# A change to a kernel

A Trainium2 kernel in raw Bass. Each change is traced through the code before it is run; then its result is given, and at the end why.

## The reference

~~~python
import numpy as np
import jax
import jax.numpy as jnp
def _softmax(x, axis=-1):
    return jax.nn.softmax(x, axis=axis)
def _gelu(x):
    return jax.nn.gelu(x, approximate=True)
def _silu(x):
    return jax.nn.silu(x)
def _sigmoid(x):
    return jax.nn.sigmoid(x)
def _layernorm(x, axis=-1, eps=1e-05):
    m = jnp.mean(x, axis=axis, keepdims=True)
    v = jnp.var(x, axis=axis, keepdims=True)
    return (x - m) / jnp.sqrt(v + eps)
def _scatter_add(tgt, idx, src, axis=0):
    return tgt.at[idx].add(src)
def _segment_sum(src, seg, n):
    return jax.ops.segment_sum(src, seg, n)
kernel_name = 'mk_gnn_ffn_d1_gnn_r8_d2da37'
def setup_inputs(seed: int=0):
    np.random.seed(seed)
    _w = jnp.asarray
    def _rec_inputs():
        import jax
        import jax.numpy as jnp
        _gk = jax.random.key(seed)
        x = -0.0003713 + 1 * jax.random.normal(jax.random.fold_in(_gk, 1), (6250, 256), jnp.float32)
        src = jax.random.randint(jax.random.fold_in(_gk, 2), (200000,), 0, 6250, jnp.int32)
        dst = jnp.minimum((6250 * jax.random.uniform(jax.random.fold_in(_gk, 3), (200000,)) ** 2.0).astype(jnp.int32), 49999)
        _o = jnp.argsort(dst, stable=True)
        src = src[_o]
        dst = dst[_o]
        return (x, src, dst)
    x, src, dst = _rec_inputs()
    def _L0_gnn_setup():
        import jax, jax.numpy as jnp
        import numpy as np
        N_NODES = 6250
        def _gcn_norm(edge_index, num_nodes):
            src, dst = (edge_index[0], edge_index[1])
            loop = jnp.arange(num_nodes, dtype=src.dtype)
            src = jnp.concatenate([src, loop])
            dst = jnp.concatenate([dst, loop])
            deg = jax.ops.segment_sum(jnp.ones_like(dst, dtype=jnp.float32), dst, num_segments=num_nodes)
            dinv = jax.lax.rsqrt(deg)
            norm = dinv[src] * dinv[dst]
            return (src, dst, norm)
        def _gcn_conv(x, W, b, src, dst, norm, num_nodes):
            h = x @ W
            msg = h[src] * norm[:, None]
            agg = jax.ops.segment_sum(msg, dst, num_segments=num_nodes)
            return agg + b
        key = jax.random.key(seed)
        ks = jax.random.split(key, 8)
        in_dim, hidden_dim, out_dim = (256, 256, 256)
        x = jax.random.normal(ks[0], (N_NODES, in_dim), dtype=jnp.float32)
        edge_index = jax.random.randint(ks[1], (2, 200000), 0, N_NODES, dtype=jnp.int32)
        def glorot(k, fan_in, fan_out):
            s = jnp.sqrt(6.0 / (fan_in + fan_out)).astype(jnp.float32)
            return jax.random.uniform(k, (fan_in, fan_out), jnp.float32, -s, s)
        return {'x': x, 'W1': glorot(ks[2], in_dim, hidden_dim), 'b1': jnp.zeros((hidden_dim,), jnp.float32), 'W2': glorot(ks[3], hidden_dim, hidden_dim), 'b2': jnp.zeros((hidden_dim,), jnp.float32), 'W3': glorot(ks[4], hidden_dim, out_dim), 'b3': jnp.zeros((out_dim,), jnp.float32), 'edge_index': edge_index}
    _L0_gnn_all = _L0_gnn_setup()
    _L0_gnn_in = {k: v for k, v in _L0_gnn_all.items() if k in ('W1', 'b1', 'W2', 'b2', 'W3', 'b3')}
    del _L0_gnn_all
    def _L0_ffn_setup():
        import jax, jax.numpy as jnp
        import numpy as np
        B, S, D = (8, 512, 256)
        H = 4 * D
        CAPACITY = 0.5
        key = jax.random.key(seed)
        ks = jax.random.split(key, 6)
        x = jax.random.normal(ks[0], (B, S, D), dtype=jnp.float32)
        attention_mask = jnp.zeros((B, 1, 1, S), dtype=jnp.float32)
        wr = jax.random.normal(ks[1], (D, 1), dtype=jnp.float32) * 0.02
        br = jnp.zeros((1,), dtype=jnp.float32)
        w1 = jax.random.normal(ks[2], (D, H), dtype=jnp.float32) * 0.02
        b1 = jnp.zeros((H,), dtype=jnp.float32)
        w2 = jax.random.normal(ks[3], (H, D), dtype=jnp.float32) * 0.02
        b2 = jnp.zeros((D,), dtype=jnp.float32)
        return {'x': x, 'attention_mask': attention_mask, 'wr': wr, 'br': br, 'w1': w1, 'b1': b1, 'w2': w2, 'b2': b2}
    _L0_ffn_all = _L0_ffn_setup()
    _L0_ffn_in = {k: v for k, v in _L0_ffn_all.items() if k in ('attention_mask', 'wr', 'br', 'w1', 'b1', 'w2', 'b2')}
    del _L0_ffn_all
    return {'x': x, 'src': src, 'dst': dst, 'L0_gnn_W1': _L0_gnn_in['W1'], 'L0_gnn_b1': _L0_gnn_in['b1'], 'L0_gnn_W2': _L0_gnn_in['W2'], 'L0_gnn_b2': _L0_gnn_in['b2'], 'L0_gnn_W3': _L0_gnn_in['W3'], 'L0_gnn_b3': _L0_gnn_in['b3'], 'L0_ffn_attention_mask': _L0_ffn_in['attention_mask'], 'L0_ffn_wr': _L0_ffn_in['wr'], 'L0_ffn_br': _L0_ffn_in['br'], 'L0_ffn_w1': _L0_ffn_in['w1'], 'L0_ffn_b1': _L0_ffn_in['b1'], 'L0_ffn_w2': _L0_ffn_in['w2'], 'L0_ffn_b2': _L0_ffn_in['b2']}
def reference(x, src, dst, L0_gnn_W1, L0_gnn_b1, L0_gnn_W2, L0_gnn_b2, L0_gnn_W3, L0_gnn_b3, L0_ffn_attention_mask, L0_ffn_wr, L0_ffn_br, L0_ffn_w1, L0_ffn_b1, L0_ffn_w2, L0_ffn_b2):
    import jax
    import jax.numpy as jnp
    def _L0_gnn_ref(x, W1, b1, W2, b2, W3, b3, edge_index):
        import jax, jax.numpy as jnp
        import numpy as np
        N_NODES = 6250
        def _gcn_norm(edge_index, num_nodes):
            src, dst = (edge_index[0], edge_index[1])
            loop = jnp.arange(num_nodes, dtype=src.dtype)
            src = jnp.concatenate([src, loop])
            dst = jnp.concatenate([dst, loop])
            deg = jax.ops.segment_sum(jnp.ones_like(dst, dtype=jnp.float32), dst, num_segments=num_nodes)
            dinv = jax.lax.rsqrt(deg)
            norm = dinv[src] * dinv[dst]
            return (src, dst, norm)
        def _gcn_conv(x, W, b, src, dst, norm, num_nodes):
            h = x @ W
            msg = h[src] * norm[:, None]
            agg = jax.ops.segment_sum(msg, dst, num_segments=num_nodes)
            return agg + b
        num_nodes = x.shape[0]
        src, dst, norm = _gcn_norm(edge_index, num_nodes)
        h = jax.nn.relu(_gcn_conv(x, W1, b1, src, dst, norm, num_nodes))
        h = jax.nn.relu(_gcn_conv(h, W2, b2, src, dst, norm, num_nodes))
        return _gcn_conv(h, W3, b3, src, dst, norm, num_nodes)
    def _L0_ffn_ref(x, attention_mask, wr, br, w1, b1, w2, b2):
        import jax, jax.numpy as jnp
        import numpy as np
        B, S, D = (8, 512, 256)
        H = 4 * D
        CAPACITY = 0.5
        b, s, d = x.shape
        weights = (jnp.einsum('bsd,do->bso', x, wr) + br)[..., 0]
        k = max(1, int(CAPACITY * s))
        kk = k - 1 if k > 1 else 1
        _, idx = jax.lax.top_k(weights, k)
        sel_idx = idx[:, :kk]
        sel = jnp.take_along_axis(x, sel_idx[:, :, None], axis=1)
        h = jax.nn.gelu(jnp.einsum('bkd,dh->bkh', sel, w1) + b1)
        y = jnp.einsum('bkh,hd->bkd', h, w2) + b2
        w_sel = jnp.take_along_axis(weights, sel_idx, axis=1)
        y = y * w_sel[..., None]
        batch_idx = jnp.arange(b)[:, None]
        processed = jnp.zeros_like(x).at[batch_idx, sel_idx].set(y)
        return processed + x
    edge_index = jnp.stack([src, dst])
    x = x + _L0_gnn_ref(_layernorm(x, axis=-1), L0_gnn_W1, L0_gnn_b1, L0_gnn_W2, L0_gnn_b2, L0_gnn_W3, L0_gnn_b3, edge_index)
    x = x + _L0_ffn_ref(_layernorm(x, axis=-1)[None], L0_ffn_attention_mask, L0_ffn_wr, L0_ffn_br, L0_ffn_w1, L0_ffn_b1, L0_ffn_w2, L0_ffn_b2)[0]
    return x
_drawn_inputs = setup_inputs
def setup_inputs(seed=0):
    import zlib
    import numpy as np
    out = dict(_drawn_inputs(seed))
    spreads = {'L0_gnn_b1': (0.0, 0.288),
     'L0_gnn_b2': (0.0, 0.1),
     'L0_gnn_b3': (0.0, 0.1),
     'L0_ffn_b1': (0.0, 0.8),
     'L0_ffn_b2': (0.0, 0.733)}
    factors = {'L0_gnn_W1': 7.881, 'L0_ffn_wr': 3.912, 'L0_ffn_w1': 4.614, 'L0_ffn_w2': 4.286}
    for name, (base, spread) in spreads.items():
        noise = np.random.default_rng([zlib.crc32(name.encode()), seed]).standard_normal(out[name].shape)
        drawn = base * np.exp(spread * noise) if base else spread * noise
        out[name] = jnp.asarray(drawn.astype(out[name].dtype))
    for name, factor in factors.items():
        out[name] = (out[name] * factor).astype(out[name].dtype)
    return out
~~~

## The kernel

This version passes the check below. Parts that the changes do not touch are left out, as marked.

~~~python
from contextlib import ExitStack
import math
import numpy as np
import concourse.bass as bass
from concourse import mybir
ALU = mybir.AluOpType
ACT = mybir.ActivationFunctionType
AX = mybir.AxisListType
F32 = mybir.dt.float32
F16 = mybir.dt.float16
I32 = mybir.dt.int32
RED = bass.bass_isa.ReduceOp
P = 128
# ... lines 14 to 16 left out
TILES = -(-N // P)
# ... lines 18 to 26 left out
TD, GATHERED = max(DENSE), min(DENSE)
TWICE = TD - GATHERED
TS = TILES - GATHERED
W = 4
WC = W * TILES
# ... lines 32 to 37 left out
WIDTH_OF = [min((4, 3), key=lambda w: steps_of(t, w) * (400 + TILES * w)) for t in range(TD)]
BASE = [P * t + i for t in range(TD) for i in range(0, P, WIDTH_OF[t])]
WIDTH = [min(WIDTH_OF[t], P - i) for t in range(TD) for i in range(0, P, WIDTH_OF[t])]
QUOTA = [quota(P * t + i, WIDTH_OF[t]) for t in range(TD) for i in range(0, P, WIDTH_OF[t])]
# ... lines 42 to 44 left out
WIDTH += [0] + [P] * TS
QUOTA += [0] + [quota(P * (GATHERED + i), P) for i in range(TS)]
WN = len(BASE)
# ... lines 48 to 50 left out
CHD = -(-DSTEPS // P)
# ... lines 52 to 54 left out
SBASE = CHD * P
FIRST = [sum(QUOTA[:w]) if w < SPARSE0 else SBASE + sum(QUOTA[SPARSE0:w]) for w in range(WNS + 1)]
SFIRST = [sum(QUOTA[SPARSE0:SPARSE0 + i]) for i in range(TS + 1)]
WINDOW_OF = {FIRST[w] + i: w for w in range(WN) for i in range(QUOTA[w])}
# ... lines 59 to 73 left out
PICK_SIZE = P * (WCOLS + 1) + SBASE + SSTEPS
SPANS = [(c, k) for c in range(CH) for k in range(WCOLS)
         if any(WINDOW_OF.get(s, -1) // P == k for s in range(c * P, c * P + P))]
TILE_SPANS = [(c, t) for c in range(CHD) for t in range(TD)
              if any(WINDOW_OF[s] in range(TILE_WINDOW[t], TILE_WINDOW[t + 1]) for s in range(c * P, min(c * P + P, DSTEPS)))]
# ... lines 79 to 94 left out
RING = 8
# ... lines 96 to 102 left out
KC = 7
# ... lines 104 to 135 left out
ORDERS = [sorted(range(TILES), key=lambda t: max(n for n, u in enumerate(s) if u[0] == t)) for s in SEQUENCES]
# ... lines 137 to 222 left out
def bank_table():
    banks, before, last, d = [], [], {}, 0
    for q in sorted(range(len(Q)), key=START.__getitem__):
# ... lines 226 to 232 left out
        before.append((q, last.get(b, -1)))
# ... lines 234 to 250 left out
def build(nc, x, x_turned, dst_rows, dst_over, dst_last, edges, gw, gb, wr, br, w1, b1, w2, b2, out):
    ctx = ExitStack()
    with ctx:
        def sb(name, shape, dt=F32):
            return ctx.enter_context(nc.sbuf_tensor(name, shape, dt))
        pair_dram = nc.dram_tensor("pair_dram", (NP, 2 * D), F32, kind="Internal").ap()
        space = {"a": sb("space_a", [P, TILES * D]), "b": sb("space_b", [P, TILES * D]),
                 "ring": sb("space_ring", [P, ASLOTS * TILES * P // 2]),
                 "tables": sb("space_tables", [P, max(SBASE + SBASE // 2 + RING * (WC + P),
                                               TILES * P // 2 + (KC + 3) * D)]),
                 "rows": sb("space_rows", [P, GR * D]), "work": sb("space_work", [P, 6 * D])}
        ones = sb("ones", [P, P])
        route = sb("route", [P, TILES])
        small, smalli = sb("small", [P, 24]), sb("smalli", [P, 8], I32)
        b1_sb, br_b = sb("b1_sb", [P, HM]), sb("br_b", [P, 1])
# ... lines 266 to 270 left out
def graph(nc, ctx, space, gathered_in, ones, route, small, smalli, b1_sb, br_b, x, x_turned, dst_rows, dst_over, dst_last, edges, gw, gb, wr, br, b1, b2, pair_dram):
    def sb(name, shape, dt=F32):
        return ctx.enter_context(nc.sbuf_tensor(name, shape, dt))
# ... lines 274 to 277 left out
    area_a, area_b, area_r, area_t, area_g, area_w = (space[n][:] for n in ("a", "b", "ring", "tables", "rows", "work"))
    adj = dram("adj", (TD, P, TILES * P), F16)
# ... lines 280 to 282 left out
    row_dram = [dram(f"row_dram{l}", (NP, 2 * D), F16) for l in range(3)]
    over = area_a[:, 0:ET + 1]
    last = area_a[:, ET + 1:ET + 1 + ETILES]
    at = ET + 1 + ETILES
    lesser = [area_t[:, ET + i * ETILES:ET + (i + 1) * ETILES] for i in range(2)]
# ... lines 288 to 291 left out
    ge = area_a[:, 0:(W + 1) * SBASE // 2].bitcast(F16).rearrange("p (r s) -> p r s", r=W + 1)
    at = (W + 1) * SBASE // 2
    DEG0 = SFIRST[TWICE]
    DEGS = SSTEPS - DEG0
    high16 = area_a[:, at:at + DEGS * 8].bitcast(F16).rearrange("p (s n) -> p s n", n=16)
    low8 = area_a[:, at + DEGS * 8:at + DEGS * 12].bitcast(F16).rearrange("p (s n) -> p s n", n=8)
    at += DEGS * 12
    tile_hot = area_a[:, at:at + len(TILE_SPANS) * (P + 4) // 2].bitcast(F16).rearrange("p (i n) -> p i n", n=P + 4)
    pick = area_r[:, 0:PICK_SIZE]
    gathered = area_r[:, PICK_SIZE:PICK_SIZE + CH * 2 * P].bitcast(I32).rearrange("p (c e i) -> p c e i", c=CH, i=2)
    found_rows = area_g[:, 0:WCOLS * P].rearrange("p (k e) -> p k e", k=WCOLS)
    at = 11 * D
    whole_i, high_i = (area_g[:, at + i * DEGS:at + i * DEGS + DEGS].bitcast(I32) for i in range(2))
    high_s, low_s = (area_g[:, at + (2 + i) * DEGS:at + (2 + i) * DEGS + (DEGS + 1) // 2].bitcast(F16)[:, 0:DEGS]
                     for i in range(2))
    slots = [area_g[:, i * D:i * D + D].bitcast(F16) for i in range(GR)]
    def more_area(l):
        return area_g if l < 1 else area_t[:, TILES * P // 2:]
    def rows_of(l):
        return more_area(l)[:, 0:D].bitcast(F16)
    def old_of(l):
        return more_area(l)[:, D:2 * D]
    def sums_of(l):
        return more_area(l)[:, 2 * D:4 * D]
    def spot_of(l):
        return more_area(l)[:, 4 * D:4 * D + P // 2].bitcast(F16)
    def items_of(l):
        return more_area(l)[:, 5 * D:5 * D + 16], more_area(l)[:, 5 * D + 16:5 * D + 24].bitcast(I32)
# ... lines 320 to 329 stand in the diff
    wr_b, b2_b, b3_b = (area_t[:, at + KC * D + i * D:at + KC * D + i * D + D] for i in range(3))
    tiles16 = [area_r[:, i * at:i * at + at].bitcast(F16).rearrange("p (k d) -> p k d", k=TILES) for i in range(ASLOTS)]
    tiles16.append(area_t[:, 0:at].bitcast(F16).rearrange("p (k d) -> p k d", k=TILES))
    SLOT_OF = (3,) + tuple((TD - 4 + m) % ASLOTS for m in range(1, 4))
    hi_i = area_w[:, 0:D].bitcast(I32).rearrange("p (c e) -> p c e", c=2)
    key_f = [area_w[:, D + i * D:2 * D + i * D].rearrange("p (c e) -> p c e", c=2) for i in range(2)]
    slo_f = [area_w[:, 3 * D + i * D:4 * D + i * D].rearrange("p (c e) -> p c e", c=2) for i in range(2)]
    ep = area_w[:, 0:2 * D].rearrange("p (i d) -> p i d", i=2)
    u_sb = area_w[:, 2 * D:4 * D].rearrange("p (i d) -> p i d", i=2)
    fresh = area_w[:, 4 * D:6 * D].rearrange("p (i f n) -> p i f n", i=2, f=HALVES)
    x_again = area_w[:, 4 * D:6 * D].rearrange("p (i d) -> p i d", i=2)
    nodes = area_b.rearrange("p (t d) -> p t d", t=TILES)
    hh = [a.bitcast(F16).rearrange("p (t d) -> p t d", t=TILES) for a in (area_a, area_b, area_a)]
    zeros = hots_f[:, 2 * D:3 * D]
    junk = [hots_f[:, i:i + P].bitcast(F16) for i in (D, D + P, 5 * D, 5 * D + P)]
    absw = hots_f[:, 3 * D:5 * D].rearrange("p (k n) -> p k n", k=HALVES)
    key_s, src_s = sb("key_s", [P, CHS * P], F16), sb("src_s", [P, CHS * P], I32)
    gw_sb, gb_sb = sb("gw_sb", [P, 3, HALVES, D]), sb("gb_sb", [P, 3, HALVES])
# ... lines 348 to 353 stand in the diff
    total, minus_mean, spread_of, rstd, shift = (moments[:, i * TILES:i * TILES + TILES] for i in range(5))
    x_junk = moments[:]
    peaks = per_node[:, 7]
    stats, aggr, rstd_x = sb("stats", [P, KC, BN]), sb("aggr", [P, KC, 2]), sb("rstd_x", [P, KC])
    cols = sb("cols", [P, 3, WCOLS + 1])
    low, first_col, thr_col = (cols[:, i, 0:WCOLS] for i in range(3))
    spans_of = sb("spans_of", [P, 3, WCOLS])
    edges_of, quota_col, width_col = (spans_of[:, i] for i in range(3))
    step_cols = sb("step_cols", [P, WCOLS, 3])
    which_col, half_less, counted, inside = (sb(n, [P, WCOLS]) for n in (
        "which_col", "half_less", "counted", "inside"))
    table = sb("table", [P, WCOLS, 2 + len(DENSE_SETS)])
    ordered = sb("ordered", [P, 2])
    shifted, wrap = area_g[:, 10 * D:10 * D + P], sb("wrap", [1, P])
    tile_i, step_i = sb("tile_i", [P, WCOLS], I32), sb("step_i", [P, CH], I32)
    step_base, step_at = sb("step_base", [P, CH, 2]), sb("step_at", [P, CH])
    step_f = sb("step_f", [P, CH])
    counts = sb("counts", [P, CHD, W + 1])
    masks = sb("masks", [P, 2, CHD])
    tile_base = sb("tile_base", [P, len(TILE_SPANS)])
    counts16 = sb("counts16", [P, CHD, W], F16)
    part_f = sb("part_f", [P, 1])
    sel, sel_n = area_g[0:16, 6 * D:10 * D].rearrange("p (l n) -> p l n", l=8), area_g[0:16, 10 * D + P:11 * D]
    degs, by_tile = sb("degs", [16, TS * 8]), sb("by_tile", [TILES, P])
    rounds_f, rounds_i = sb("rounds_f", [1, 4]), sb("rounds_i", [1, 2], I32)
    eps_sb = sb("eps", [P, 1])
    order, worst = small[:, 1:2], small[:, 0:1]
    (c_init, c_pool, c_dve, last_in, over_in, first_in, weights_in, later_in) = (sem(n) for n in (
# ... lines 382 to 392 left out
    (hot, used, evac, looped, stored_0, stored_s) = (sem(n) for n in (
        "hot", "used", "evac", "loops_added", "zeros_stored_first", "zeros_stored"))
# ... lines 395 to 410 left out
    pw = [ps(f"pw{i}", [P, 2, 512]) for i in range(2)]
# ... lines 412 to 414 left out
    spilled = [both[:], pw[1][:, 1, :], pw[1][:, 1, :]]
    consts_1, consts_2 = pw[0][:, 0, 0:WCOLS], pw[0][:, 1, 0:WCOLS]
    next_consts = pw[1][:, 0, 0:2 * WCOLS].rearrange("p (i k) -> p i k", i=2)
    nexts, worst_row = ag[1][:, 64:64 + WCOLS], ag[1][:, 128:256]
    disorder, bound_sum = pw[1][:, 1, 0:1], ag[1][:, 0:D]
# ... lines 420 to 427 left out
    def bank(q):
        return (ag[0][:], ag[1][:], ag[2][:], pw[0][:, 0, :], pw[0][:, 1, :], pw[1][:, 0, :])[BANK[q]]
    with nc.Block() as block:
        @block.vector
        def _(dve):
            def noted(ins, name=None):
                steps["all"] += 1
                if name:
                    steps[name] = steps["all"]
                ins.then_inc(c_dve, 1)
            def done(ins, name=None):
                noted(ins, name)
                dve.wait_ge(c_dve, steps["all"])
            noted(dve.memset(ones[:], 1.0), "ones of one")
            noted(dve.memset(zeros, 0.0), "zeros")
            noted(dve.memset(ones16[:], 1.0), "ones")
            done(dve.memset(wrap[:], 0.0))
            noted(dve.memset(cols[:, 0, WCOLS:WCOLS + 1], float(E)))
            noted(dve.memset(cols[:, 1, WCOLS:WCOLS + 1], float(FIRST[WNS])))
            noted(dve.memset(cols[:, 2, WCOLS:WCOLS + 1], float(NP)))
            noted(dve.memset(pick, 0.0))
# ... lines 449 to 463 left out
            done(dve.scalar_tensor_tensor(area_t[:, 0:ET], over[:, 0:ET], 1.0, over[:, 1:ET + 1], ALU.mult, ALU.is_gt,
                                          accum_out=order), "order")
            dve.wait_ge(p_sum, 1)
            for f in range(HALVES):
                noted(dve.scalar_tensor_tensor(gw_sb[:, 0, f], colsum, -1.0 / D, gw_sb[:, 0, f], ALU.mult, ALU.add), "centred")
            dve.wait_ge(c_pool, CONSTANTS)
            def picks(first):
                for k, a, b in PICKS:
                    if (k == 0) == first:
                        q, at_s = QUOTA[a], PICK_AT[k] + FIRST[a] - FIRST[k * P]
                        noted(dve.tensor_scalar(pick[:, at_s:at_s + q * (b - a)].rearrange("p (w i) -> p w i", i=q),
                                                which_row[:, a:b].unsqueeze(2).broadcast_to([P, b - a, q]), which_col[:, k:k + 1],
                                                None, ALU.is_equal), "picks")
            def lows(ks):
                for k in range(ks.start, ks.stop):
                    dve.wait_ge(row_in[k], 16)
                    noted(dve.tensor_scalar(found_rows[:, k], found_rows[:, k], thr_col[:, k:k + 1], 0.0, ALU.is_lt,
                                            ALU.add, accum_out=inside[:, k:k + 1]))
                dve.wait_ge(c_dve, steps["all"])
                done(dve.scalar_tensor_tensor(low[:, ks], counted[:, ks], float(P), inside[:, ks], ALU.mult, ALU.add))
                done(dve.tensor_scalar(low[:, ks], low[:, ks], ordered[:, 0:1], None, ALU.mult), "low")
                done(dve.scalar_tensor_tensor(step_cols[:, ks, 2], first_col[:, ks], float(-P), low[:, ks], ALU.mult, ALU.add),
                     f"low of step zero {ks.start}")
            def place_steps(i):
                c = (slice(0, FIRST_CHUNKS), slice(FIRST_CHUNKS, CH))[i]
                dve.wait_ge(p_steps, i + 1)
                done(dve.tensor_tensor(step_f[:, c], of_steps[i][:, :, 2], step_at[:, c], ALU.add))
                noted(dve.tensor_scalar(step_i[:, c], step_f[:, c], float(E), None, ALU.min), f"edges of steps {i}")
                done(dve.tensor_copy(step_base[:, c], of_steps[i][:, :, 0:2]), f"base of steps {i}")
            picks(True)
            dve.wait_ge(p_const, 3)
            done(dve.tensor_tensor(spans_of[:, 1:3], next_consts, cols[:, 1:3, 0:WCOLS], ALU.subtract))
            noted(dve.tensor_copy(step_cols[:, :, 0], thr_col))
            noted(dve.tensor_copy(step_cols[:, :, 1], width_col))
            dve.wait_ge(p_order, 1)
            done(dve.tensor_copy(ordered[:, 1:2], disorder))
            done(dve.tensor_scalar(ordered[:, 0:1], ordered[:, 1:2], 0.0, None, ALU.is_equal))
            lows(slice(0, 1))
# ... lines 502 to 507 stand in the diff
                amax, scale, unscale = (small[:, base + i:base + i + 1] for i in range(3))
                done(dve.tensor_scalar(amax, bound, 2.0 ** -90, None, ALU.max))
                done(dve.tensor_scalar(smalli[:, l:l + 1], amax.bitcast(I32), 0x7F800000, None, ALU.bitwise_and))
                done(dve.tensor_scalar(scale.bitcast(I32), smalli[:, l:l + 1], -1.0, float((127 + 127 + 13) << 23), ALU.mult,
                                       ALU.add))
                done(dve.tensor_scalar(unscale, smalli[:, l:l + 1].bitcast(F32), 2.0 ** -13, None, ALU.mult))
            def factors(l):
                scale, unscale = (small[:, 9 + 3 * l + i:10 + 3 * l + i] for i in range(2))
                done(dve.tensor_scalar(unfactor[:, l], dinv, unscale, None, ALU.mult))
                done(dve.tensor_scalar(factor[:, l], dinv, scale, None, ALU.mult))
                if l == 0:
                    done(dve.tensor_tensor(factor[:, 0], factor[:, 0], rstd, ALU.mult))
                steps[f"factors {l}"] = steps["all"]
            def unpack(b):
                cs, n = BATCHES[b], len(BATCHES[b])
                c = slice(cs[0], cs[0] + n)
                dst, src = gathered[:, c, :, 0], gathered[:, c, :, 1]
                for one in cs:
                    dve.wait_ge(pair_in[one], 16)
                if b >= 2:
                    dve.wait_ge(batch_t, b - 1)
                key_b, slo_b = key_f[b % 2][:, 0:n], slo_f[b % 2][:, 0:n]
                done(dve.tensor_tensor(key_b, dst, step_base[:, c, 0:1].broadcast_to([P, n, P]), ALU.subtract))
                if cs[0] >= CHD:
                    done(dve.tensor_copy(slo_b, src), f"unpacked {b}")
                else:
                    done(dve.tensor_scalar(hi_i[:, 0:n], src, 7, None, ALU.arith_shift_right))
                    noted(dve.scalar_tensor_tensor(key_b, key_b, float(TILES), hi_i[:, 0:n], ALU.mult, ALU.add))
                    done(dve.scalar_tensor_tensor(slo_b, hi_i[:, 0:n], float(-P), src, ALU.mult, ALU.add), f"unpacked {b}")
            def digits():
                dve.wait_ge(settled, len(BATCHES))
                done(dve.tensor_copy(whole_i, key_s[:, DEG0:SSTEPS]))
                done(dve.tensor_scalar(high_i, whole_i, 3, None, ALU.arith_shift_right))
                done(dve.tensor_copy(high_s, high_i))
                done(dve.scalar_tensor_tensor(low_s, high_i, -8.0, key_s[:, DEG0:SSTEPS], ALU.mult, ALU.add))
                noted(dve.tensor_tensor(high16, iota16[:, 0:16].unsqueeze(1).broadcast_to([P, DEGS, 16]),
                                        high_s.unsqueeze(2).broadcast_to([P, DEGS, 16]), ALU.is_equal))
                noted(dve.tensor_tensor(low8, iota16[:, 0:8].unsqueeze(1).broadcast_to([P, DEGS, 8]),
                                        low_s.unsqueeze(2).broadcast_to([P, DEGS, 8]), ALU.is_equal), "digits")
            def from_row(r):
                noted(dve.tensor_scalar(ge[:, r, :], key, float(r * TILES), None, ALU.is_ge), f"from {r}")
            def hot_tiles(first, last_one):
                for i in range(first, last_one):
                    c, t = TILE_SPANS[i]
                    noted(dve.tensor_scalar(tile_base[:, i:i + 1], step_base[:, c, 0:1], float(W - 1 - P * t), None, ALU.add))
                dve.wait_ge(c_dve, steps["all"])
                for i in range(first, last_one):
                    noted(dve.tensor_scalar(tile_hot[:, i], iota16[:, 0:P + 4], tile_base[:, i:i + 1], None, ALU.is_equal),
                          f"hot tile {i}")
            def step_masks():
                for r in range(2):
                    noted(dve.tensor_scalar(masks[:, r], step_base[:, 0:CHD, 1], float(r + 2), None, ALU.is_gt))
            def counts_of_steps():
                dve.wait_ge(counted_s, 1)
                done(dve.tensor_copy(counts[:], step_counts.rearrange("p (c r) -> p c r", r=W + 1)), "counts read")
                done(dve.tensor_tensor(counts16[:], counts[:, :, 0:W], counts[:, :, 1:W + 1], ALU.subtract))
                for r in range(2):
                    noted(dve.tensor_tensor(counts16[:, :, r + 2], counts16[:, :, r + 2], masks[:, r], ALU.mult),
                          "counts of steps")
            def compare_quotas():
# ... lines 568 to 571 left out
                noted(dve.scalar_tensor_tensor(table[:, :, 0], quota_col, float(P), low, ALU.mult, ALU.add))
                noted(dve.tensor_copy(table[:, :, 1], thr_col))
# ... lines 574 to 577 left out
                noted(dve.tensor_scalar(rounds_f[:, 2:3], ordered[0:1, 1:2], 0.0, float(ETILES), ALU.is_gt, ALU.mult))
            def count_rounds():
                dve.wait_ge(p_worst, 1)
                done(dve.tensor_reduce(rounds_f[:, 0:1], worst_row[0:1], AX.X, ALU.max))
                done(dve.tensor_scalar(rounds_f[:, 0:1], rounds_f[:, 0:1], 0.0, float(P - 1), ALU.max, ALU.add))
                done(dve.tensor_copy(rounds_i[:, 0:1], rounds_f[:, 0:1]))
                done(dve.tensor_scalar(rounds_i[:, 0:1], rounds_i[:, 0:1], 7, None, ALU.arith_shift_right))
                done(dve.tensor_copy(rounds_f[:, 0:1], rounds_i[:, 0:1]))
                done(dve.tensor_tensor(rounds_f[:, 0:1], rounds_f[:, 0:1], rounds_f[:, 2:3], ALU.max))
                done(dve.tensor_scalar(rounds_f[:, 1:2], rounds_f[:, 0:1], 1.0, float(WN - 1), ALU.min, ALU.mult))
                noted(dve.tensor_scalar(rounds_f[:, 1:2], rounds_f[:, 1:2], 1.0, None, ALU.add))
                done(dve.tensor_scalar(rounds_f[:, 0:1], rounds_f[:, 0:1], 1.0, None, ALU.max))
                done(dve.tensor_copy(rounds_i[:], rounds_f[:, 0:2]), "rounds")
            def bounds(stage):
                if stage:
                    dve.wait_ge(p_sum, stage + 1)
                    done(dve.tensor_reduce(small[:, 1 + stage:2 + stage], bound_sum, AX.X, ALU.max), f"bound {stage}")
                if stage == 0:
                    noted(dve.tensor_tensor(absw, gw_sb[:, 0], gw_sb[:, 0], ALU.mult), "squares")
                elif stage < 3:
                    dve.wait_ge(weights_in, 112)
                    noted(dve.scalar_tensor_tensor(absw, gw_sb[:, stage], -1.0, gw_sb[:, stage], ALU.mult, ALU.max),
                          f"magnitudes {stage}")
                    noted(dve.tensor_reduce(small[:, 4 + stage:5 + stage], bias_rows[stage - 1], AX.X, ALU.max,
                                            apply_absolute_value=True))
            def one_hots(j):
                r = j % RING
                if j >= RING:
                    dve.wait_ge(used, 2 * (j - RING + (2 if j % 2 == 0 else 1)))
# ... lines 607 to 616 stand in the diff
                                         ALU.mult, ALU.subtract).then_inc(lo_1, 1)
            def sum_tile(q):
                l, t = q // TILES, Q[q]
                if IS_DENSE[q]:
                    dve.wait_ge(agg_d, DENSE_NO[q] + 1)
                else:
                    dve.wait_ge(g_used, SPARSE_STEP[q] + steps_gathered(t))
                dve.wait_ge(e_scaled, q + 1)
                if l < 2:
                    if q >= 2:
                        dve.wait_ge(turned_s, q - 1)
                    tile = u_sb[:, q % 2]
                else:
                    tile = nodes[:, t]
                f = unfactor[:, l, t:t + 1]
                dve.scalar_tensor_tensor(tile, bank(q)[:, 0:D], f, ep[:, q % 2], ALU.mult, ALU.add).then_inc(part_sum, 1)
                dve.wait_ge(part_sum, q + 1)
                dve.scalar_tensor_tensor(tile, bank(q)[:, D:2 * D], f, tile, ALU.mult, ALU.add).then_inc(summed, 1)
            def low_tile(q):
                l, t = q // TILES + 1, Q[q]
                dve.wait_ge(hi_s, q + 1)
                dve.scalar_tensor_tensor(hh[l][:, t, D:2 * D], ph[:, 0:D], factor[:, l, t:t + 1], hh[l][:, t, 0:D],
                                         ALU.mult, ALU.subtract).then_inc(lo_s, 1)
            def spot_steps(n):
                if n == 0:
                    dve.wait_ge(stored_0, 16)
                    dve.wait_ge(stored_s, 32)
                if n >= HOTS // 4:
                    dve.wait_ge(g_used, SPOT_GROUPS[n - HOTS // 4][1])
                s = STEP_TILE[SPOT_GROUPS[n][0]]
                dve.tensor_tensor(hots_area[:, n % (HOTS // 4)], iota_many[:], key_s[:, s:s + 4].unsqueeze(1).broadcast_to([P, P, 4]),
                                  ALU.is_equal).then_inc(spot, 1)
# ... lines 649 to 658 left out
            def chained(ins):
                done_x["n"] += 1
                ins.then_inc(stat_s, 1)
# ... lines 662 to 671 left out
            def norm_group(g):
                n = NORMS[g]
                mine = [Q[2 * TILES + NORM_FROM[g] + i] for i in range(n)]
                for i, t in enumerate(mine):
                    ins = dve.bn_stats(stats[:, i, :], nodes[:, t])
                    ins.then_inc(stat_s, 1)
# ... lines 678 to 702 left out
            def upto(limit):
                for u in range(at["u"] + 1, limit + 1):
                    for q in SUMS.get(u, ()):
# ... lines 706 to 710 left out
                    for q in LOWS.get(u, ()):
# ... lines 712 to 714 left out
                    for n in SPOTS.get(u, ()):
# ... lines 716 to 765 left out
                j += 1
            upto(UNITS + 300)
        @block.tensor
        def _(pe):
            def turn_batch(b):
                n = len(BATCHES[b])
                pe.wait_ge(c_dve, steps[f"unpacked {b}"])
                if b:
                    pe.wait_ge(settled, b)
                for i in range(n):
                    pe.transpose(ag[0][:, i * P:i * P + P], key_f[b % 2][:, i], ident[:])
                    mm = pe.transpose(ag[0][:, 2 * P + i * P:3 * P + i * P], slo_f[b % 2][:, i], ident[:])
                mm.then_inc(batch_t, 1)
            def product_first(t):
                pe.wait_ge(xt_in[t // KC], 16)
                if t >= 2:
                    pe.wait_ge(l_h, t - 1)
                for f in range(HALVES):
                    mm = pe.matmul(first_bank[t % 2], nodes[:, t, f * P:(f + 1) * P], gw_sb[:, 0, f, :], start=f == 0,
                                   stop=f == HALVES - 1)
                mm.then_inc(l_mm, 1)
            def step(s):
                w, j, i = WINDOW_OF[s], s // 2, s % 2
                v = GROUP_OF[w]
                t, a, b = EGROUPS[v]
                if s == FIRST[a] and v >= 2:
                    pe.wait_ge(evac, v - 1)
                if i == 0:
# ... lines 794 to 800 stand in the diff
                    step(s)
            def unit(u):
                q, i = UNIT[u]
                l, t = q // TILES, Q[q]
                if i == 0 and BANK_BEFORE[q] >= 0:
                    pe.wait_ge(summed, BANK_BEFORE[q] + 1)
                if IS_DENSE[q]:
                    if i == 0:
                        if l == 0 and t == PE_LOOPS:
                            pe.wait_ge(evac, PER_TILE * (t + 1))
                        elif l == 0:
                            pe.wait_ge(looped, t + (t < PE_LOOPS))
                        else:
                            m = DENSE_NO[q] - DENSE[0]
                            pe.wait_ge(a_in[SLOT_OF[m % 4]], 16 * (m // 4 + 1))
                    a = tiles16[t % ASLOTS if l == 0 else SLOT_OF[(DENSE_NO[q] - DENSE[0]) % 4]]
                    first_of_layer = q % TILES == 0
                    k = ORDERS[l - 1][i] if l and first_of_layer else i
                    if first_of_layer:
                        if l == 0:
                            pe.wait_ge(lo_1, k + 1)
                        else:
                            pe.wait_ge(lo_s, (l - 1) * TILES + i + 1)
                    own = l == 0 and t == PE_LOOPS
                    if own and i == 0:
                        pe.matmul(bank(q), ident16[:], hh[l][:, t, :], start=True, stop=False)
                    mm = pe.matmul(bank(q), a[:, k, :], hh[l][:, k, :], start=i == 0 and not own, stop=i == TILES - 1)
                    if i == TILES - 1:
# ... lines 829 to 929 left out
            for j in range(SCAN):
# ... lines 931 to 967 left out
                if j == SPOTS_OF_AT:
# ... lines 969 to 971 left out
                    pe.matmul(degrees, ident16[:], ones16[:, 0:1].broadcast_to([P, TILES]), start=True, stop=False,
                              skip_group_check=True)
                if SPOTS_OF_AT <= j < DEGREES_AT:
                    per = -(-TD // (DEGREES_AT - SPOTS_OF_AT))
                    for t in range((j - SPOTS_OF_AT) * per, min((j - SPOTS_OF_AT + 1) * per, TD)):
                        mine = [i for i, (c, e) in enumerate(TILE_SPANS) if e == t]
                        for i in mine:
                            pe.wait_ge(c_dve, steps[f"hot tile {i}"])
# ... lines 980 to 1002 left out
        def _(act):
            act.preload_act_table(ACT.Sqrt)
            def stat_op(n):
# ... lines 1006 to 1009 left out
                if i < KC:
                    ins = act.activation(tiles[:, i], tiles[:, i], ACT.Copy, accum_out=total[:, g * KC + i:g * KC + i + 1])
                elif i == KC:
                    act.wait_ge(moment, n)
                    ins = act.activation(minus_mean[:, s], total[:, s], ACT.Copy, scale=-1.0 / D)
                elif i < 15:
                    t = g * KC + i - 8
                    act.wait_ge(moment, max(n - 3, 16 * g + 8))
                    ins = act.activation(junk[i % 4], tiles[:, i - 8], ACT.Square, bias=minus_mean[:, t:t + 1],
                                         accum_out=spread_of[:, t:t + 1])
                else:
                    act.wait_ge(moment, n)
                    ins = act.activation(rstd[:, s], spread_of[:, s], ACT.Sqrt, bias=eps_sb[:], scale=1.0 / D)
                ins.then_inc(moment, 1)
# ... lines 1024 to 1026 left out
            def settle(b):
                cs, n = BATCHES[b], len(BATCHES[b])
                act.wait_ge(batch_t, b + 1)
                key_b, slo_b = ag[0][:, 0:n * P], ag[0][:, 2 * P:2 * P + n * P]
                if cs[0] >= CHD:
                    s = slice((cs[0] - CHD) * P, (cs[0] - CHD + n) * P)
                    act.activation(key_s[:, s], key_b, ACT.Copy)
                    act.activation(src_s[:, s], slo_b, ACT.Copy).then_inc(settled, 1)
                else:
                    s = slice(cs[0] * P, (cs[0] + n) * P)
                    act.activation(key[:, s], key_b, ACT.Copy)
# ... lines 1038 to 1040 left out
            def evac_group(v):
# ... lines 1042 to 1051 left out
                target, d, n = tiles16[t % ASLOTS], BASE[a] - P * t, sum(WIDTH[a:b])
                if b - a == 2 * PER_BANK[WIDTH_OF[t]]:
                    act.activation(target[:, :, d:d + n].rearrange("p s (h d) -> p s h d", h=2),
                                   pw[v % 2][:, :, 0:n // 2 * TILES].rearrange("p h (d s) -> p s h d", s=TILES),
                                   ACT.Copy).then_inc(evac, 1)
                else:
                    act.activation(target[:, :, d:d + n], pw[v % 2][:, 0, 0:n * TILES].rearrange("p (d s) -> p s d", s=TILES),
# ... lines 1059 to 1063 left out
            def relu(q):
# ... lines 1065 to 1068 left out
                for f in range(HALVES):
                    ins = act.activation(fresh[:, q % 2, f, :], px[:, f * P:(f + 1) * P], ACT.Relu, bias=gb_sb[:, l, f:f + 1])
                ins.then_inc(relued, 1)
# ... lines 1072 to 1090 left out
            def upto(limit):
                for u in range(at["u"] + 1, limit + 1):
                    for q in TURNS.get(u, ()):
                        relu(q)
                    for q in LOWS.get(u, ()):
# ... lines 1096 to 1100 left out
                    for q in EXTRAS.get(u, ()):
                        extra_scaled(q)
                    for q in SUMS.get(u, ()):
# ... lines 1104 to 1126 left out
            for j in range(SCAN):
# ... lines 1128 to 1138 left out
                if j == DIGITS_AT:
                    act.wait_ge(c_dve, steps["bound 1"])
                    act.activation(small[:, 7:8], small[:, 2:3], ACT.Sqrt, scale=D * 1.01 ** 2).then_inc(rooted, 1)
                    act.dma_start(extra[0].rearrange("(t p) d -> p t d", p=P),
                                  zeros.unsqueeze(1).broadcast_to([P, TILES, D])).then_inc(stored_0, 16)
# ... lines 1144 to 1167 left out
        def _(pool):
# ... lines 1169 to 1193 left out
            pool.iota(iota16[:], pattern=[[1, WC]], base=0, channel_multiplier=0, **small_ok).then_inc(c_pool, 1)
# ... lines 1195 to 1212 left out
            for l in range(8):
                pool.tensor_scalar(sel[:, l, :], sel_n, float(l), None, ALU.is_equal).then_inc(c_pool, 1)
# ... lines 1215 to 1221 left out
            def each(ins):
                ins.then_inc(more_step, 1)
# ... lines 1224 to 1226 left out
            def moved(ins):
                ins.then_inc(more_in, 16)
# ... lines 1229 to 1231 left out
            def spill(l):
# ... lines 1233 to 1242 left out
                with pool.Fori(0, again):
                    each(pool.memset(which, 0.0))
                    with pool.Fori(0, inner):
# ... lines 1246 to 1255 left out
                        each(pool.tensor_scalar(more_hot, iota16[:, 0:P], node, None, ALU.is_equal))
# ... lines 1257 to 1318 left out
        def _(sp):
            sp.dma_start(last, dst_last.broadcast_to([P, ETILES])).then_inc(last_in, 16)
# ... lines 1321 to 1331 left out
            for l in range(3):
# ... lines 1333 to 1336 left out
                if l < 2:
                    sp.dma_start(bias_rows[l], gb[l].rearrange("(o d) -> o d", o=1).broadcast_to([P, D])).then_inc(weights_in, 16)
# ... lines 1339 to 1341 left out
            sp.dma_start(br_b[:], br.rearrange("(o d) -> o d", o=1).broadcast_to([P, 1])).then_inc(later_in, 16)
# ... lines 1343 to 1357 left out
            for l in range(1, 3):
                sp.dma_start(extra[l].rearrange("(t p) d -> p t d", p=P),
                             zeros.unsqueeze(1).broadcast_to([P, TILES, D])).then_inc(stored_s, 16)
# ... lines 1361 to 1405 left out
            for u in range(UNITS + 300):
                for n in STORES.get(u, ()):
                    store_tile(n)
                if u == FETCH_AT[0]:
                    sp.wait_ge(used, DSTEPS)
                    with nc.allow_non_contiguous_dma(reason="small vectors"):
                        sp.dma_start(wr_b, wr.rearrange("d o -> o d").broadcast_to([P, D])).then_inc(later_in, 16)
                    sp.dma_start(b2_b, b2.rearrange("(o d) -> o d", o=1).broadcast_to([P, D])).then_inc(later_in, 16)
                    sp.dma_start(b3_b, gb[2].rearrange("(o d) -> o d", o=1).broadcast_to([P, D])).then_inc(later_in, 16)
                for m in FETCHES.get(u, ()):
                    fetch_tile(m)
                for q in EXTRA_INS.get(u, ()):
                    fetch_extra(q)
                for q in ROWS_OUT.get(u, ()):
                    store_rows(q)
                for g in PAIRS_OUT.get(u, ()):
# ... lines 1422 to 1424 left out
def finish(nc, space, gathered_in, ones, route, small, smalli, pair_dram, br_b, w1, b1_sb, w2, out):
    with ExitStack() as ctx:
# ... lines 1427 to 1432 left out
        at = TILES * P // 2 + KC * D
        wr_b, b2_b = tables[:, at:at + D], tables[:, at + D:at + 2 * D]
        hid = [ring[:, i * HM * BLOCK * P:(i + 1) * HM * BLOCK * P].rearrange("p (m n) -> p m n", m=HM) for i in range(2)]
        hot = ring[:, 0:TILES * P // 2].bitcast(F16).rearrange("p (t n) -> p t n", t=TILES)
        at = TILES * P // 2
        own = ring[:, at:at + (TILES * SLOTS + 1) // 2].bitcast(F16)[:, 0:TILES * SLOTS].rearrange("p (t c) -> p t c", t=TILES)
        at += (TILES * SLOTS + 1) // 2
        owned = ring[:, at:at + TILES * SLOTS].bitcast(F16).rearrange("p (t i c) -> p t i c", t=TILES, i=2)
# ... lines 1441 to 1450 left out
        at = 7 * 2 * 64
# ... lines 1452 to 1454 left out
        slot_c16 = spare[:, at + 320:at + 320 + 32].bitcast(F16)[:, 0:TILES]
        tile16 = spare[:, at + 352:at + 352 + 32].bitcast(F16)[:, 0:TILES]
        iota16 = spare[:, at + 384:at + 448].bitcast(F16)
# ... lines 1458 to 1481 left out
        with nc.Block() as block:
# ... lines 1483 to 1491 left out
            def _(dve):
                def noted(ins, name=None):
                    steps["all"] += 1
                    if name:
                        steps[name] = steps["all"]
                    ins.then_inc(s_v, 1)
                def done(ins, name=None):
                    noted(ins, name)
                    dve.wait_ge(s_v, steps["all"])
# ... lines 1501 to 1506 left out
                noted(dve.memset(zeros, 0.0))
# ... lines 1508 to 1511 left out
                for r, (shift, n) in enumerate(ROUNDS):
                    done(dve.tensor_tensor(tried_i[:, 0:n], masks[:, r, 0:n], bound.broadcast_to([P, n]), ALU.bitwise_xor))
                    done(dve.tensor_tensor(flags[:, 0:n], score.unsqueeze(1).broadcast_to([P, n, TILES]),
                                           tried[:, 0:n].unsqueeze(2).broadcast_to([P, n, TILES]), ALU.is_ge))
# ... lines 1516 to 1521 left out
                noted(dve.tensor_scalar(picked[:, 0:TILES], score, edge, None, ALU.is_gt))
                noted(dve.tensor_scalar(picked[:, TILES:2 * TILES], score, edge, None, ALU.is_equal), "picked")
# ... lines 1524 to 1533 left out
                noted(dve.tensor_copy(slot_c16, slot_c))
                done(dve.scalar_tensor_tensor(slot_q, slot_c, float(-P), where, ALU.mult, ALU.add))
                done(dve.tensor_tensor(own, iota16[:, 0:SLOTS].unsqueeze(1).broadcast_to([P, TILES, SLOTS]),
                                       slot_c16.unsqueeze(2).broadcast_to([P, TILES, SLOTS]), ALU.is_equal))
                dve.tensor_tensor(owned[:, :, 0], own, tile16.unsqueeze(2).broadcast_to([P, TILES, SLOTS]), ALU.mult)
                dve.tensor_scalar(owned[:, :, 1], own, part_f, None, ALU.mult)
                for t in range(TILES):
                    dve.tensor_scalar(hot[:, t], iota16, slot_q[:, t:t + 1], None, ALU.is_equal).then_inc(s_hot, 1)
                dve.wait_ge(s_list, 1)
                done(dve.tensor_copy(place[:, 0:SLOTS], listed[:, SLOTS:2 * SLOTS]))
                noted(dve.scalar_tensor_tensor(list_i, listed[:, 0:SLOTS], float(P), place[:, 0:SLOTS], ALU.mult, ALU.add), "list")
# ... lines 1545 to 1571 left out
            def _(pool):
# ... lines 1573 to 1577 left out
                pool.iota(iota16, pattern=[[1, P]], base=0, channel_multiplier=0, **small_ok).then_inc(s_c, 1)
# ... lines 1579 to 1600 left out
            def _(pe):
# ... lines 1602 to 1608 left out
                for t in range(TILES):
                    pe.wait_ge(s_hot, t + 1)
                    mm = pe.matmul(listed, hot[:, t], owned[:, t].rearrange("p i c -> p (i c)"), start=t == 0, stop=t == TILES - 1)
# ... lines 1612 to 1690 left out
~~~

## The check

Each version is built for the chip and then run in the instruction-level simulator with its race detector on. The run must end, and the outputs must be finite and agree with the reference within bounds. A version can fail by a data race, a semaphore race, a deadlock, NaN or inf, wrong values, a read of memory that it has not written, or a refusal by the build. The simulator fills memory that was never written with NaN and refuses most reads of bytes that still belong to an earlier tile.

## Change 1, to the kernel above

~~~diff
--- before.py
+++ after.py
@@ -320,10 +320,10 @@
     hots_area = sb("hots", [P, HOTS // 4, P, 4], F16)
     hots_f = hots_area[:].rearrange("p s n i -> p (s n i)").bitcast(F32)
     bias_rows = [hots_f[:, 0:D], area_w[:, 5 * D:6 * D]]
-    key = area_t[:, 0:SBASE]
+    key = area_t[:, 0:SBASE // 2].bitcast(F16)
     slo = area_t[:, SBASE:SBASE + SBASE // 2].bitcast(F16)
     at = SBASE + SBASE // 2
-    ohi = area_t[:, at:at + RING * WC].bitcast(F16).rearrange("p (r i n) -> p r i n", r=RING, i=2)
+    ohi = area_t[:, at:at + RING * WC].bitcast(F16).rearrange("p (r n i) -> p r n i", r=RING, i=2)
     olo = area_t[:, at + RING * WC:at + RING * (WC + P)].bitcast(F16).rearrange("p (r n i) -> p r n i", r=RING // 2, i=4)
     at = TILES * P // 2
     xn = area_t[:, at:at + KC * D].rearrange("p (i d) -> p i d", i=KC)
@@ -348,6 +348,7 @@
     ident, ident16, ones16 = sb("ident", [P, P]), sb("ident16", [P, P], F16), sb("ones16", [P, P], F16)
     zeros16 = sb("zeros16", [P, P], F16)
     iota16, iota_many = sb("iota16", [P, WC], F16), sb("iota_many", [P, P, 4], F16)
+    iota_two = sb("iota_two", [P, WC, 2], F16)
     per_node = sb("per_node", [P, 8, TILES])
     dinv, factor, unfactor = per_node[:, 0], per_node[:, 1:4], per_node[:, 4:7]
     moments = sb("moments", [P, D])
@@ -502,6 +503,7 @@
             dve.wait_ge(c_pool, CONSTANTS + LATER_CONSTANTS)
             place_steps(0)
             done(dve.tensor_copy(iota_many[:], iota16[:, 0:P].unsqueeze(2).broadcast_to([P, P, 4])))
+            noted(dve.tensor_copy(iota_two[:], iota16[:].unsqueeze(2).broadcast_to([P, WC, 2])))
             picks(False)
             def scales(l, bound):
                 base = 8 + 3 * l
@@ -607,10 +609,9 @@
                 if j % 2 == 0:
                     dve.tensor_tensor(olo[:, r // 2], iota_many[:], slo[:, 2 * j:2 * j + 4].unsqueeze(1).broadcast_to([P, P, 4]),
                                       ALU.is_equal)
-                for i in range(2):
-                    n = (TILES * WIDTH[WINDOW_OF.get(2 * j + i, 0)] + 1) // 2 * 2
-                    ins = dve.tensor_scalar(ohi[:, r, i, 0:n], iota16[:, 0:n], key[:, 2 * j + i:2 * j + i + 1], None, ALU.is_equal)
-                ins.then_inc(hot, 1)
+                n = TILES * max(WIDTH[WINDOW_OF.get(2 * j + i, 0)] for i in range(2))
+                dve.tensor_tensor(ohi[:, r, 0:n], iota_two[:, 0:n], key[:, 2 * j:2 * j + 2].unsqueeze(1).broadcast_to([P, n, 2]),
+                                  ALU.is_equal).then_inc(hot, 1)
             def low_first(t):
                 dve.wait_ge(hi_1, t + 1)
                 dve.scalar_tensor_tensor(hh[0][:, t, D:2 * D], nodes[:, t, :], factor[:, 0, t:t + 1], hh[0][:, t, 0:D],
@@ -794,7 +795,7 @@
                     pe.wait_ge(hot, j + 1)
                 half, at_c = (w - a) // PER_BANK[WIDTH_OF[t]], (w - a) % PER_BANK[WIDTH_OF[t]] * WIDTH_OF[t] * TILES
                 n = WIDTH[w] * TILES
-                pe.matmul(pw[v % 2][:, half, at_c:at_c + n], olo[:, j % RING // 2, :, j % 2 * 2 + i], ohi[:, j % RING, i, 0:n],
+                pe.matmul(pw[v % 2][:, half, at_c:at_c + n], olo[:, j % RING // 2, :, j % 2 * 2 + i], ohi[:, j % RING, 0:n, i],
                           start=s == FIRST[w], stop=s == FIRST[w] + QUOTA[w] - 1, skip_group_check=True).then_inc(used, 1)
             def pair(j):
                 for s in range(2 * j, min(2 * j + 2, DSTEPS)):
~~~

### Trace

1. The diff, hunk by hunk.
 - Hunk 1: `key` shrinks from `area_t[:, 0:SBASE]` in F32 to F16 over `area_t[:, 0:SBASE // 2]`. `ohi` keeps its bytes, with axes reordered from (r, i, n) to (r, n, i).
 - Hunk 2: new SBUF tensor `iota_two`, `[P, WC, 2]` F16.
 - Hunk 3: a DVE copy fills `iota_two` through `noted`, so `c_dve` counts one more.
 - Hunk 4: in `one_hots`, two `tensor_scalar` instructions become one `tensor_tensor` that increments `hot`.
 - Hunk 5: the moving operand of the dense matmul becomes `ohi[:, j % RING, 0:n, i]`.

2. Shape of `ohi`. RING is 8, W is 4. TILES is 49 if N is the 6250 nodes of the reference, so WC is 196. The slice has 8*196 = 1568 F32 columns, hence 3136 F16 elements. With r=8 and i=2, n = 3136/16 = 196. The largest n written is 49*4 = 196, so it fits exactly. `olo` still starts at `at + RING * WC`, so nothing overlaps it.

3. Which elements are written and read. For pair j, `n = TILES * max(WIDTH[...])`. The matmul reads `WIDTH[w] * TILES` columns of its own i. Where a pair spans a window of 3 and one of 4, n = 196 and the reads are 147 and 196. Where both are 3, n = 147 and the odd length is harmless, since each n carries an i pair. Where a tile ends in a narrow window (128 in threes leaves 2), the max still covers each read. Every read column has been written in this trip.

4. Ring reuse. At j = 0 to 7 there is no wait. At j = 8, an even j, the wait is `used >= 2*(8-8+2)` = 4, so steps 0 to 3 are finished. That frees `ohi` slot 0 and `olo` slot 0. At j = 9 it is 2*(9-8+1) = 4, and slot 1 was read by steps 2 and 3. A middle j = 21 waits for 2*(13+1) = 28, covering steps 26 and 27 of pair 13, which used slot 5. The new instruction covers both i in one slot, and both steps are covered by the wait.

5. The `hot` count. Before, only the last `tensor_scalar` of a pair incremented; now the single `tensor_tensor` does. It is one per j either way, and `pe.wait_ge(hot, j + 1)` matches. On even j the `olo` instruction stands ahead with no increment. Could PE see unfinished `olo`? The Trainium skill's PSUM page gives VectorE's queue as strict FIFO, and its VectorE page says the next op does not start until the pipe empties, with the warning that this is no visibility fence for a consumer following directly on DVE. Here the consumer is PE, behind the completion of a later DVE instruction with over a hundred elements. The ordering relied on is the same relation, `olo` followed by an incrementing `ohi` op; one fewer op stands between, but the last op always carried the signal.

6. The last pair. If DSTEPS is odd, `2*j+1` equals DSTEPS and `WINDOW_OF.get(..., 0)` returns window 0 for it, width 3 or 4. The key slice reaches DSTEPS+1, at most SBASE, since SBASE = CHD*128. Chunks are settled whole, `cs[0] * P` to `(cs[0] + n) * P`, so that column is written. `pair` stops at DSTEPS, so PE never reads it.

7. `iota_two`. It reads `iota16[:]`, all WC entries, made by `pool.iota` with `pattern=[[1, WC]]` and a `c_pool` increment; the wait `c_pool, CONSTANTS + LATER_CONSTANTS` precedes. The copy is only `noted`. Is there a wait before `one_hots` reads it? The keys must pass through `unpack`, whose `done(...)` calls wait for `steps["all"]`, a count that includes this copy. The first `one_hots` needs settled keys, so those waits lie between. The extra `c_dve` count flows into every named step through the `steps` dictionary, so no target is off by one.

8. Operand legality. `iota_two[:, 0:n]` is [P, n, 2], and key is `[P, 2]` unsqueezed and broadcast to [P, n, 2], last step 1. The output is [P, n, 2] contiguous. All are F16 in SBUF, starting at partition 0, so the two-input quadrant rule is met. The form matches the `olo` op. The moving matmul operand has a step of 2 elements, 4 bytes, with partition in dim 0; it starts on a 2-byte multiple, legal for F16. It addresses one bank of at most 196 outputs per step.

9. `key` as F16: other readers. `from_row` compares with 0, 49, 98, 147, 196 by `is_ge`; an F16 tensor input is legal and the immediate stays F32. `settle` writes `key[:, s]` from PSUM with ACT; the destination is SBUF, so the 4-byte PSUM write rule does not apply. The removed half of the area is merely idle. The lines between 1038 and 1040 are left out; `slo` is not altered.

10. Exactness. In-window keys are (dst-base)*49 + (src>>7), from 0 to 195, integers exact in F16. Could a large outside key round into that range? F16 integers are exact to 2048, and rounding is monotonic, so a key of 196 or more stays at 196 or above. Negative keys stay negative. Both `is_equal` and `is_ge` therefore give the same bits as F32.

11. Overflow. F16 ends at 65504, and a key passes it when dst-base is about 1337 or more. Do real steps reach that? Edges are sorted and a step only runs past its window by quota slack; around node 1000 there are about 40 edges per node, so a surplus step of 128 covers some 3 nodes. Padding steps DSTEPS to SBASE are different: `pick` was cleared with `memset(pick, 0.0)`, so their base appears to be 0, and their edge offset depends on `step_at`, whose formula is left out. Such a key can exceed 65504 and become inf.

12. Effect of such an inf. In `one_hots` it could only be compared, giving 0. In `ge` it gives 1 in all five rows, just as the large F32 value did, and adjacent count differences are 0. No multiplication by the inf key is printed. The output remains finite. Whether an inf in an unused intermediate is itself refused cannot be settled from the lines; the stated requirement is on outputs.

13. Space. The added tensor takes 196*2*2 = 784 bytes per partition. The total cannot be formed from the printed lines.

14. Weighing. Ring slots, counts, shapes and exactness close. The riskiest new access is the F16 `key` read, closed by monotone rounding above 196 and by compares only. The remaining doubts are an inf in padded keys and 784 bytes more of SBUF. The forecast is that it passes.

Verdict before the run: it passes the check (chance of passing: 72 in 100).

### Result

The version produced NaN or inf.

~~~text
NonfiniteError: space_tables has 3328 nonfinite elements, 1.26953125%
~~~

## Trying a fix

Steps 11 and 12 found this: 3328 is 128 partitions times 26, and 1.26953125% makes the total 128 times 2048, likely all of `key` with 26 padding steps infinite. A repair can bound the key before F16; `unpack` still holds the row difference apart in F32.

~~~diff
--- before.py
+++ after.py
@@ -534,4 +534,5 @@
                     done(dve.tensor_copy(slo_b, src), f"unpacked {b}")
                 else:
+                    noted(dve.tensor_scalar(key_b, key_b, float(P), None, ALU.min))
                     done(dve.tensor_scalar(hi_i[:, 0:n], src, 7, None, ALU.arith_shift_right))
                     noted(dve.scalar_tensor_tensor(key_b, key_b, float(TILES), hi_i[:, 0:n], ALU.mult, ALU.add))
~~~

Capping the row difference at 128 bounds the key near 6320, finite in F16 and still above 196, so every equality and every `is_ge` gives the same answer. The following `done` waits for the added `noted`, and named counts move through `steps`. Remaining risks are a large negative difference, which the count of whole columns makes unlikely, a literal `c_dve` target in a left-out line, and a second fault hidden so far. Chance of passing: 85 in 100.

The patched version passed the check.

The run confirms that capping the row difference from above removes the nonfinite values, and that the extra `c_dve` count harms nothing; it was not run on a chip. The reading of 2048 columns as `key` rests on left-out lines. The patch removes the overflow and gives up no part of the change. By the printed readers every comparison gives the same answer with and without it, so as far as the printed lines show it only quiets the check and does not alter what the kernel computes. It leaves the lower side open: a difference below about -1337 would still become -inf, and an `ALU.max` in the same instruction would bound it.

## Why change 1 failed

The rule comes from the message: a nonfinite value in an intermediate buffer fails too when later code compares it as a float. Before the change `key` was F32, which holds the largest product. On a chip (not run), the printed readers only compare: an over-range key gives 0 in `is_equal` and 1 in `is_ge`, whether inf or 65504, as the large F32 value did. So probably only the checker objects.

The trace in hindsight. Step 12 went wrong. It discounted what step 11 had reached with "The output remains finite" and "the stated requirement is on outputs". The first sentence is not shown to be false, but it does not decide the check. The check also lists NaN or inf among the ways to fail, without limiting it to outputs. Step 14 then counted the `key` read as closed by monotone rounding and compares, and its forecast of a pass was wrong.

Whether the inf arises was left hanging on `step_at`. The printed code already pointed to it: `memset(pick, 0.0)`, `picks` filling only quota columns, `cs[0] * P` to `(cs[0] + n) * P` settled whole, and `dst` running to 6249. A padding step whose base is 0 overflows F16 whenever its edges have a `dst` from about 1338 up.

Step 10 holds for finite keys, and the comparison argument in step 12 holds for the inf; they support harmless arithmetic, not a pass. The recounts in steps 2 and 4 hold. The trace named no second fault, and the patched version showed none.

To carry over. When a buffer is narrowed to F16, bound every value written to it, padding steps included, against 65504. An inf that later code only compares still fails a check that looks at intermediate memory.
